# A change to a kernel

A Trainium2 kernel in Tile. Each change is traced through the code before it is run; then its result is given, and at the end why.

## The inputs

The reference program's inputs, by name, type and shape:

~~~text
L0_attn_x: float32 [4, 1024, 128]
L0_attn_W_in: float32 [128, 512]
L0_attn_conv_w: float32 [256, 4]
L0_attn_conv_b: float32 [256]
L0_attn_W_xproj: float32 [256, 40]
L0_attn_W_dt: float32 [8, 256]
L0_attn_b_dt: float32 [256]
L0_attn_A_log: float32 [256, 16]
L0_attn_D: float32 [256]
L0_attn_W_out: float32 [256, 128]
L0_ffn_wg: float32 [128, 8]
L0_ffn_w1: float32 [8, 128, 512]
L0_ffn_b1: float32 [8, 512]
L0_ffn_w2: float32 [8, 512, 128]
L0_ffn_b2: float32 [8, 128]
L1_attn_Wq: float32 [128, 128]
L1_attn_Wk: float32 [128, 128]
L1_attn_Wv: float32 [128, 128]
L1_attn_Wo: float32 [128, 128]
L1_attn_Wf1: float32 [128, 8]
L1_attn_Wf2: float32 [8, 128]
L1_attn_Wg1: float32 [128, 8]
L1_attn_Wg2: float32 [8, 128]
L1_attn_norm_weight: float32 [128]
L1_ffn_phi_w: float32 [2048, 128]
L1_ffn_phi_b: float32 [2048]
L1_ffn_expert_w: float32 [64, 128, 128]
L1_ffn_expert_b: float32 [64, 128]
~~~

## The kernel

This version passes the check below. Parts that the changes do not touch are left out, as marked.

~~~python
from contextlib import ExitStack
from types import SimpleNamespace
import concourse.bass as bass
import concourse.tile as tile
from concourse import mybir
from concourse._compat import with_exitstack
from concourse.masks import make_identity, make_upper_triangular
F32 = mybir.dt.float32
I32 = mybir.dt.int32
BF16 = mybir.dt.bfloat16
AF = mybir.ActivationFunctionType
ALU = mybir.AluOpType
AX = mybir.AxisListType
PSUM = bass.MemoryType.PSUM
DRAM = bass.MemoryType.DRAM
P = 128
B, S, D = 4, 1024, 128
T = B * S
NT = T // P
EPS = 1e-5
E, K, H, CAP = 8, 2, 512, 1024
NHC = H // P
NSLOT = E * CAP
NSB = NSLOT // P
DI, DS, DC, DR = 256, 16, 4, 8
# ... lines 26 to 31 stand in the diff
NH, HD = 16, 8
GO = 32
ENGINES = {
    mybir.EngineType.PE, mybir.EngineType.DVE, mybir.EngineType.Activation,
    mybir.EngineType.Pool,
}
COLS = {}
_n = 0
for _name, _w in (
    ("b1", E * NHC),
    ("conv_b", NC),
    ("b_dt", NC),
    ("D", NC),
    ("A_log", NC * DS),
    ("norm_w", 1),
):
    COLS[_name] = slice(_n, _n + _w)
    _n += _w
NCOLS = _n
@with_exitstack
def macaron_kernel(ctx: ExitStack, tc: tile.TileContext, a: dict, out: bass.AP):
    nc = tc.nc
    const = ctx.enter_context(tc.tile_pool(name="const", bufs=1))
    small = ctx.enter_context(tc.tile_pool(name="small", bufs=2))
    dram = ctx.enter_context(tc.tile_pool(name="dram", bufs=1, space=DRAM))
    x = const.tile([P, NT, D], F32, name="x")
    x_in = a["x"].rearrange("b (j p) d -> p (b j) d", p=P)
    for j in range(0, NT, 4):
        nc.sync.dma_start(out=x[:, j : j + 4, :], in_=x_in[:, j : j + 4, :])
    def load(name, shape, pool=const, eng=nc.scalar):
        t = pool.tile(shape, F32, name=name, tag=name)
        eng.dma_start(out=t, in_=a[name])
        return t
    cols = load("cols", [P, NCOLS])
    wg = load("wg", [D, E])
# ... lines 67 to 81 left out
    def ln_begin(tag):
        return (
            const.tile([P, NT, 2], F32, name=f"mv{tag}"),
            const.tile([P, NT], F32, name=f"rstd{tag}"),
            const.tile([P, NT], F32, name=f"nmr{tag}"),
# ... lines 87 to 95 left out
        )
    def ln_stats(ln, j0, n=4):
        ln_sums(ln, j0, n)
        ln_eps(ln, j0, n)
    def ln_pow(ln, j0, n=4):
        js = slice(j0, j0 + n)
        nc.gpsimd.tensor_tensor(
            ln[1][:, js], ln[1][:, js], half_t.to_broadcast([P, n]), ALU.pow
        )
    def ln_minus(ln, j0, n=4):
        mv, rstd, nmr = ln
        js = slice(j0, j0 + n)
        nc.vector.scalar_tensor_tensor(
            nmr[:, js], mv[:, js, 0], -1.0, rstd[:, js], ALU.mult, ALU.mult
        )
    def ln_root(ln, j0, n=4):
        ln_pow(ln, j0, n)
        ln_minus(ln, j0, n)
    def ln_group(ln, j0):
        ln_stats(ln, j0)
        ln_root(ln, j0)
    def ln_stats_act(ln, j0, n=4):
        mv, rstd, nmr = ln
        js = slice(j0, j0 + n)
        junk = small.tile([P, D], F32, name="junk")
# ... lines 121 to 126 stand in the diff
            )
        nc.scalar.activation(
            rstd[:, js], mv[:, js, 1], AF.Identity, bias=eps_t, scale=1.0 / D
        )
    def ln_root_pool(ln, j0, n=4):
        _, rstd, nmr = ln
        js = slice(j0, j0 + n)
        nc.gpsimd.tensor_tensor(
            rstd[:, js], rstd[:, js], half_t.to_broadcast([P, n]), ALU.pow
        )
        nc.gpsimd.tensor_tensor(nmr[:, js], nmr[:, js], rstd[:, js], ALU.mult)
    def ln_pieces(ln, j):
        yield
        ln_sums(ln, j, 2)
        yield
        ln_sums(ln, j + 2, 2)
        ln_eps(ln, j)
        yield
        ln_pow(ln, j)
        yield
        yield
        ln_minus(ln, j)
        yield
        yield
        yield
# ... lines 152 to 156 left out
    def moe_routes(tag, tp):
        xn_d = dram.tile([T, D], F32, name=f"xn_d{tag}")
# ... lines 159 to 172 left out
        rev = iota("rev", [P, E], [[-1, E]], base=E)
        p1 = iota("p1", [P, 1], [[0, 1]], base=1, mult=1)
        spare = iota("spare", [P, NSB], [[P, NSB]], base=K * T + 1, mult=1)
        keep = tp.tile([P, E, K * NT], F32, name="keep")
        nc.gpsimd.memset(keep, 1.0)
        nc.gpsimd.memset(keep[:, :, 0:1], 0.0)
        mask = tp.tile([P, E, 1 + K * NT], BF16, name="mask")
        nc.gpsimd.iota(
            mask[:, :, 0:1], [[CAP // P, E], [0, 1]], base=0, channel_multiplier=0,
            allow_small_or_imprecise_dtypes=True,
        )
        m = tp.tile([P, K, NT], F32, name="m")
        t1 = tp.tile([P, NT], F32, name="t1")
        end = tp.tile([P, K, NT], F32, name="end")
        sc = tp.tile([P, NT, E], F32, name="sc")
        eq = tp.tile([P, NT, E], F32, name="eq")
        xn_v = xn_d.rearrange("(j p) d -> p j d", p=P)
        lgs = tp.tile([P, NT, E], F32, name="lgs")
        def tiles(j, ln, eng, xp, ps, tag=None):
            xn = xp.tile([P, 4, D], F32, name="xr")
            for i in range(4):
                ln_apply(xn[:, i, :], j + i, ln)
            yield
            pt = ps.tile([P, 4, P], F32, name="pt", tag=tag or "pt")
            for i in range(4):
                nc.tensor.transpose(pt[:, i, :], xn[:, i, :], ident)
            yield
            eng.dma_start(out=xn_v[:, j : j + 4, :], in_=xn)
# ... lines 201 to 212 stand in the diff
            bc = [P, w, E]
            rev_b = rev.unsqueeze(1).to_broadcast(bc)
            s_, q_ = lg, eq[:, js, :]
            for k in range(K):
                o = 1 + k * NT + js.start
                mk = mask[:, :, o : o + w].rearrange("p e j -> p j e")
                nc.vector.tensor_reduce(m[:, k, js], s_, AX.X, ALU.max)
                nc.vector.tensor_tensor(
                    q_, s_, m[:, k, js].unsqueeze(2).to_broadcast(bc), ALU.is_equal
                )
                nc.vector.tensor_tensor(q_, q_, rev_b, ALU.mult)
                nc.vector.tensor_reduce(t1[:, js], q_, AX.X, ALU.max)
                t1_b = t1[:, js].unsqueeze(2).to_broadcast(bc)
                nc.vector.tensor_tensor(mk, rev_b, t1_b, ALU.is_equal)
                if k + 1 < K:
                    nc.vector.scalar_tensor_tensor(
                        sc[:, js, :], mk, -1e30, s_, ALU.mult, ALU.add
                    )
                    s_ = sc[:, js, :]
                nc.vector.tensor_scalar(
                    end[:, k, js], t1[:, js], -float(CAP), float((E + 1) * CAP),
                    ALU.mult, ALU.add,
                )
        def slots(src, dest, gate):
            with ExitStack() as s1:
                sp = s1.enter_context(tc.tile_pool(name=f"rslot{tag}", bufs=1))
                wk = s1.enter_context(tc.tile_pool(name=f"rwork{tag}", bufs=4))
                ps1 = s1.enter_context(tc.tile_pool(name=f"rps1{tag}", bufs=1, space=PSUM))
                colp = ps1.tile([P, P], F32, name="colp")
                nc.scalar.copy(colp, col)
                C = K * NT
                tot = ps1.tile([P, E * C], F32, name="tot")
                nc.tensor.matmul(tot, ones, mask[:, :, 0:C], start=True, stop=True)
                pre = ps1.tile([P, E * C], F32, name="pre")
                nc.tensor.matmul(pre, tri, mask[:, :, 1:], start=True, stop=True)
                pos = sp.tile([P, E * C], F32, name="pos")
# ... lines 249 to 252 left out
                pos3 = pos.rearrange("p (e c) -> p e c", e=E)
                nc.vector.tensor_tensor(pos3, pos3, mask[:, :, 1:], ALU.mult)
                slot = sp.tile([P, C], F32, name="slot")
                nc.vector.tensor_reduce(
                    slot, pos.rearrange("p (e c) -> p c e", e=E), AX.X, ALU.add
# ... lines 258 to 287 left out
                        hv[:, :, 0, :], hi, col[:, cs].unsqueeze(2).to_broadcast(hb), ALU.mult
                    )
                    nc.scalar.activation(hv[:, :, 1, :], hi, AF.Copy, scale=p1)
                    for i in range(W):
                        nc.tensor.matmul(
                            inv, lo[:, i, :], hv[:, i, :, :],
                            start=(c0 + i == 0), stop=(c0 + i == C - 1),
                        )
                none = sp.tile([P, NSB], F32, name="none")
                nc.vector.tensor_scalar(none, inv[:, 1, :], 0.0, None, ALU.is_equal)
                nc.vector.tensor_tensor(none, none, spare, ALU.mult)
                row = sp.tile([P, NSB], F32, name="row")
                nc.scalar.copy(row, inv[:, 1, :])
                nc.vector.scalar_tensor_tensor(
                    row, inv[:, 0, :], float(P), row, ALU.mult, ALU.add
                )
                nc.vector.scalar_tensor_tensor(dest, row, -1.0, none, ALU.add, ALU.add)
                nc.vector.tensor_scalar(src, dest, T - 1, None, ALU.bitwise_and)
                d = sp.tile([P, NT], F32, name="d")
                nc.gpsimd.tensor_tensor(d, m[:, 1, :], m[:, 0, :], ALU.subtract)
                nc.scalar.activation(d, d, AF.Exp)
                g1 = sp.tile([P, NT], F32, name="g1")
                nc.gpsimd.tensor_scalar(g1, d, 1.0, 2.0, ALU.add, ALU.mult)
                nc.vector.reciprocal(gate[:, 0, :], g1)
                nc.vector.tensor_tensor(gate[:, 1, :], gate[:, 0, :], d, ALU.mult)
# ... lines 313 to 319 stand in the diff
            wk = s1.enter_context(tc.tile_pool(name=f"ework{tag}", bufs=3))
            ps = s1.enter_context(tc.tile_pool(name=f"eps{tag}", bufs=2, space=PSUM))
            psh = s1.enter_context(tc.tile_pool(name=f"epsh{tag}", bufs=4, space=PSUM))
            NBLK = NSB // 4
            gs, dTs, hTs, eos = {}, {}, {}, {}
            spacer = wk.tile([P, 1], F32, name="spacer")
            def gather(c):
                gs[c] = gp.tile([P, D], F32, name="g")
                nc.gpsimd.indirect_dma_start(
                    out=gs[c], out_offset=None, in_=xn_d,
                    in_offset=bass.IndirectOffsetOnAxis(ap=src[:, c : c + 1], axis=0),
                )
            def scatter(c):
                d = nc.gpsimd.indirect_dma_start(
                    out=y2_d,
                    out_offset=bass.IndirectOffsetOnAxis(ap=dest[:, c : c + 1], axis=0),
                    in_=eos[c // 4][:, c % 4, :], in_offset=None,
                )
                tc.declare_no_dep(d.ins, group=f"rows{tag}", reason="rows of their own")
                tc.add_to_no_dep_group(f"rows{tag}", d.ins)
            def turn(blk):
                pt = ps.tile([P, 4, P], F32, name="pt")
                for i in range(4):
                    nc.tensor.transpose(pt[:, i, :], gs.pop(blk * 4 + i), ident)
                dTs[blk] = wk.tile([P, 4 * P], F32, name="dT")
                nc.vector.tensor_copy(dTs[blk], pt.rearrange("p i q -> p (i q)"))
            def hidden(blk):
                e = blk * 4 * P // CAP
                dT = dTs.pop(blk)
# ... lines 349 to 358 left out
            def output(blk):
                e = blk * 4 * P // CAP
                hT = hTs.pop(blk)
                po = ps.tile([P, 4, D], F32, name="po")
# ... lines 363 to 394 left out
    def combine(gate, ln, n=2, tag=None):
        y_v = y2_d[: K * T, :].rearrange("(k j p) d -> p k j d", k=K, p=P)
        ys = {}
        def bring(j, yp):
            if j < NT:
# ... lines 400 to 440 left out
    def mamba_layer(ln, ln_next, first, route, rxp):
        HB = 512
        NJ = HB // P
        bc_d = dram.tile([B, 2, 2, DS, HB], F32, name="bc_d")
        with ExitStack() as s:
            wp = s.enter_context(tc.tile_pool(name="mw", bufs=1))
            xp = s.enter_context(tc.tile_pool(name="mx", bufs=2))
            bp = s.enter_context(tc.tile_pool(name="mb", bufs=2))
            tp = s.enter_context(tc.tile_pool(name="mtmp", bufs=2))
            wk = s.enter_context(tc.tile_pool(name="mwork", bufs=4))
            ps = s.enter_context(tc.tile_pool(name="mps", bufs=1, space=PSUM))
            psb = s.enter_context(tc.tile_pool(name="mpsb", bufs=1, space=PSUM))
# ... lines 453 to 455 left out
            w_x = load("w_x", [P, NC, XO[2] + DS], wp)
# ... lines 457 to 459 left out
            nc.scalar.dma_start(
                out=cw.rearrange("p k c -> p (k c)"), in_=a["conv_wT"].partition_broadcast(P)
            )
            for k in range(DC):
                nc.vector.tensor_tensor(cw[:, k, :], cw[:, k, :], w_in[:, :DI], ALU.mult)
            def col(name, c):
                i = COLS[name].start + c
                return cols[:, i : i + 1]
            A = wp.tile([P, NC * DS], F32, name="A")
            nc.scalar.activation(A, cols[:, COLS["A_log"]], AF.Exp)
            nc.vector.tensor_scalar(A, A, -1.0, None, ALU.mult)
            dg = wp.tile([P, NC, P], F32, name="dg")
            for c in range(NC):
                nc.vector.tensor_scalar(dg[:, c, :], ident, col("D", c), None, ALU.mult)
            xTs = [wp.tile([P, DC - 1 + S], F32, name=f"xT{i}") for i in range(2)]
            for t in xTs:
                nc.gpsimd.memset(t[:, 0 : DC - 1], 0.0)
            def prologue(b, h, r, ps=ps, tag="mm"):
                r.update(b=b, h=h)
                xT = xTs[b % 2]
                o = DC - 1 + h * HB
                xns = []
                for i in range(NJ):
                    g = b * (S // P) + h * NJ + i
                    xn = wk.tile([P, D], F32, name="xn")
# ... lines 485 to 496 stand in the diff
                pu = None
                for q in range(2 * NC + 1):
                    old, c = pu, q % NC
                    if q > 0:
                        if q <= NC:
                            nc.scalar.activation(
                                uc[:, q - 1, :], old, AF.Identity, bias=col("conv_b", q - 1)
                            )
                        else:
                            nc.scalar.copy(zs[:, q - 1 - NC, :], old)
                    if q < 2 * NC:
                        pu = ps.tile([P, HB], F32, name="pu", tag=tag)
                    if q < NC:
                        for k in range(DC):
                            nc.tensor.matmul(
                                pu, cw[:, k, c * P : (c + 1) * P],
                                xT[:, k + h * HB : k + h * HB + HB],
                                start=(k == 0), stop=(k == DC - 1),
                            )
                    elif q < 2 * NC:
                        nc.tensor.matmul(
                            pu, w_in[:, q * P : (q + 1) * P], xT[:, o : o + HB],
                            start=True, stop=True,
                        )
# ... lines 521 to 524 left out
                dbc = r["dbc"] = bp.tile([XO[2] + DS, HB], F32, name="dbc")
                pp = ps.tile([P, HB], F32, name="pp", tag=tag)
                for c in range(NC):
                    nc.tensor.matmul(
                        pp[: XO[2] + DS, :], w_x[:, c, :], uc[:, c, :],
# ... lines 530 to 532 left out
                nc.scalar.copy(dbc, pp[: XO[2] + DS, :])
                for i in range(2):
                    nc.sync.dma_start(
                        out=bc_d[b, h, i], in_=dbc[XO[1 + i] : XO[1 + i] + DS, :]
# ... lines 537 to 542 left out
                for c in range(NC + 1):
# ... lines 544 to 549 left out
                        )
                    if c < NC:
                        pd = ps.tile([P, HB], F32, name="pd", tag=tag)
                        nc.tensor.matmul(
                            pd, w_dt[:, c * P : (c + 1) * P], dbc[:DR, :],
                            start=True, stop=True,
                        )
                    yield
                nc.scalar.activation(e, e, AF.Exp, scale=-1.0)
                w = tp.tile([P, HB, NC], F32, name="w")
                nc.scalar.activation(w, e, AF.Identity, bias=one_t)
                yield
                l = tp.tile([P, HB, NC], F32, name="l")
                nc.scalar.activation(l, w, AF.Ln)
                yield
                nc.vector.scalar_tensor_tensor(w, w, -1.0, e, ALU.add, ALU.subtract)
                nc.vector.tensor_tensor(l, l, w, ALU.subtract)
                yield
                nc.vector.tensor_tensor(delta, delta, l, ALU.add)
                nc.vector.tensor_tensor(
                    du, delta, uc.rearrange("p c t -> p t c"), ALU.mult
                )
                r.update(zs=zs, uc=uc, delta=delta, du=du)
                yield
            one_t = wp.tile([P, 1], F32, name="one_t")
# ... lines 575 to 580 stand in the diff
                    r["C", n // NG] = wk.tile([P, NG, HB], F32, name="Cs", bufs=3)
                    nc.sync.dma_start(
# ... lines 583 to 589 stand in the diff
                    )
                else:
                    r["B", n] = psb.tile([P, HB], F32, name="pb")
                    o = XO[1]
                    nc.tensor.matmul(
                        r["B", n],
                        ident[o : o + DS, o + n : o + n + 1].to_broadcast([DS, P]),
# ... lines 597 to 603 stand in the diff
                    ALU.mult,
                )
            def decay(r, n):
                for c in range(NC):
                    dA = r["dA", n, c] = psa.tile([P, HB], F32, name="dA")
                    nc.scalar.activation(
                        dA, r["delta"][:, :, c], AF.Exp,
                        scale=A[:, c * DS + n : c * DS + n + 1],
                    )
            def scan(r, n):
                b, h = r["b"], r["h"]
                dBu = r.pop(("dBu", n))
                hst = r["h", n] = wk.tile([P, HB, NC], F32, name="hst")
                for c in range(NC):
                    nc.vector.tensor_tensor_scan(
                        hst[:, :, c], r.pop(("dA", n, c)), dBu[:, :, c],
                        0.0 if h == 0 else carry[b][:, c, n : n + 1],
                        ALU.mult, ALU.add,
                    )
            def keep(r, n):
                b = r["b"]
                if r["h"] == 0:
                    if n == 0:
                        carry[b] = xp.tile([P, NC, DS], F32, name="carry")
                    nc.scalar.copy(carry[b][:, :, n], r["h", n][:, HB - 1, :])
# ... lines 629 to 635 stand in the diff
                if n == 0:
                    r["py"] = psy.tile([P, NC, HB], F32, name="py")
                    for c in range(NC):
                        nc.tensor.matmul(
                            r["py"][:, c, :], dg[:, c, :], r["uc"][:, c, :],
                            start=True, stop=False,
                        )
                hc = r.pop(("hc", n))
                for c in range(NC):
                    nc.tensor.matmul(
                        r["py"][:, c, :], ident, hc[:, :, c], start=False, stop=(n == DS - 1)
                    )
            def epilogue(r):
                zs = r["zs"]
                nc.vector.tensor_tensor(zs, zs, r["py"], ALU.mult)
                yield
                yield
                po = ps.tile([P, NJ, D], F32, name="po", tag="mm")
                for i in range(NJ):
                    for c in range(NC):
                        nc.tensor.matmul(
                            po[:, i, :], zs[:, c, i * P : (i + 1) * P], w_out[:, c, :],
                            start=(c == 0), stop=(c == NC - 1),
                        )
                yield
                jj = r["b"] * (S // P) + r["h"] * NJ
                nc.vector.tensor_tensor(
# ... lines 663 to 672 stand in the diff
            rs = [{} for _ in halves]
            units = [(i, n) for i in range(len(halves)) for n in range(DS)]
            def at(f, k):
                if 0 <= k < len(units):
                    f(rs[units[k][0]], units[k][1])
            with tc.manual_schedule(engines=ENGINES):
                bring, pieces = first
                for j in range(0, 16, 4):
                    bring(j, wk)
                run(pieces(0, wk))
                others = (_ for j in range(4, NT, 4) for _ in pieces(j, wk))
                for _ in prologue(*halves[0], rs[0], psa, "dA"):
                    for _ in range(3):
                        next(others, None)
                run(others)
                for k in range(3):
                    at(fetch, k)
                at(feed, 0)
                at(feed, 1)
                at(decay, 0)
                at(decay, 1)
                LEAD = 5
                ahead, old, behind = (iter(()) for _ in range(3))
                for k in range(-LEAD, len(units) + 7):
                    if k % DS == DS - LEAD and (k + LEAD) // DS + 1 < len(rs):
                        i = (k + LEAD) // DS + 1
                        old, ahead = ahead, prologue(*halves[i], rs[i])
                    if k < 0:
                        next(ahead, None)
# ... lines 702 to 719 stand in the diff
    def soft_weights(pool):
        phiN = load("phiT", [D, NS], pool)
        pbc = pool.tile([P, NSC], F32, name="pbc")
        flag = pool.tile([1, 1], I32, name="flag")
        with (
            tc.tile_pool(name="fold", bufs=2) as wk,
            tc.tile_pool(name="foldp", bufs=2, space=PSUM) as ps,
        ):
            pb = wk.tile([NSC, P], F32, name="pb", bufs=1)
            nc.scalar.dma_start(out=pb, in_=a["phib"].rearrange("(c p) -> c p", p=P))
            ones = wk.tile([P, P], F32, name="ones", bufs=1)
            nc.gpsimd.memset(ones, 1.0)
            n2 = wk.tile([P, NS // 512], F32, name="n2", bufs=1)
            for q in range(NS // 512):
                qs = slice(q * 512, (q + 1) * 512)
                sq = wk.tile([P, 512], F32, name="sq")
                nc.scalar.activation(sq, phiN[:, qs], AF.Square)
                pn = ps.tile([P, 512], F32, name="pn")
                nc.tensor.matmul(pn, ones, sq, start=True, stop=True)
                nc.vector.tensor_reduce(n2[:, q : q + 1], pn, AX.X, ALU.max)
                pr = ps.tile([P, 512], F32, name="pr")
                nc.tensor.matmul(
                    pr, ident[:, D - 1 : D].to_broadcast([P, P]), phiN[:, qs],
                    start=True, stop=True,
                )
                nc.vector.tensor_tensor(phiN[:, qs], pr, phiN[:, qs], ALU.subtract)
            pt = ps.tile([P, 512], F32, name="pt", tag="pn")
            nc.tensor.transpose(pt[:, :NSC], pb, ident[:NSC, :NSC])
            nc.scalar.copy(pbc, pt[:, :NSC])
# ... lines 749 to 753 left out
            pc = ps.tile([P, 512], F32, name="pc", tag="pr")
# ... lines 755 to 760 left out
            nc.scalar.activation(pb, pb, AF.Copy, scale=-1.0)
            pb_d = dram.tile([1, NS], F32, name="pb_d")
            nc.sync.dma_start(out=pb_d.rearrange("o (c p) -> (o c) p", p=P), in_=pb)
# ... lines 764 to 782 left out
    def soft_bounded(phiN, phiM, pbc, ew, eb, tag, ln, first=None, rest=None, after=None, last=False, yp=None):
# ... lines 784 to 786 left out
        NK = 2 * NT
# ... lines 788 to 791 left out
        with ExitStack() as s:
            sp = s.enter_context(tc.tile_pool(name=f"soft{tag}", bufs=1))
# ... lines 794 to 797 left out
            wk = s.enter_context(tc.tile_pool(name=f"swk{tag}", bufs=4))
            psl = s.enter_context(tc.tile_pool(name=f"spl{tag}", bufs=2, space=PSUM))
            psm = s.enter_context(tc.tile_pool(name=f"spm{tag}", bufs=4, space=PSUM))
            xT = sp.tile([P, T], F32, name="xT")
            nc.gpsimd.memset(xT[96:P, :], 1.0)
            yt = sp.tile([P, NSC, D], F32, name="yt")
            nmh = sp.tile([P, NT, 2], F32, name="nmh")
            nm = sp.tile([P, NT], F32, name="nm")
# ... lines 806 to 819 left out
            def take(g):
                nc.scalar.copy(
                    xT[: D - 1, g * TB : (g + 1) * TB], pts.pop(g)[: D - 1, :TB]
                )
            def logits(k):
                j, hf = divmod(k, 2)
                l = ls[k] = psl.tile([P, HS], F32, name="l", tag="l")
                for q in range(2):
                    o = hf * HS + q * 512
                    nc.tensor.matmul(
                        l[:, q * 512 : (q + 1) * 512], xT[:, j * P : (j + 1) * P],
                        phiN[:, o : o + 512], start=True, stop=True,
                    )
                nc.vector.tensor_reduce(nmh[:, j, hf : hf + 1], l, AX.X, ALU.min)
            def expo(k):
                j, hf = divmod(k, 2)
                exs[k] = ep.tile([P, NG, PS], F32, name="ex", tag="e")
                nc.scalar.activation(
                    exs[k].rearrange("p n s -> p (n s)"), ls.pop(k), AF.Exp,
# ... lines 839 to 844 left out
            def weigh(k):
                dms[k] = dp.tile([P, NG, PS], F32, name="dm", tag="d")
                nc.gpsimd.tensor_tensor(
                    dms[k], exs.pop(k), sms.pop(k).unsqueeze(2).to_broadcast([P, NG, PS]),
                    ALU.mult,
                )
            def spread(k):
                j, hf = divmod(k, 2)
                dmf = dms.pop(k).rearrange("p n s -> p (n s)")
                for q in range(2):
                    if j == 0:
                        px[hf * 2 + q] = psm.tile([P, 512], F32, name="px", tag="m")
                    nc.tensor.matmul(
                        px[hf * 2 + q], xns[j // 4][:, j % 4, :],
                        dmf[:, q * 512 : (q + 1) * 512],
                        start=(j == 0), stop=(j == NT - 1),
                    )
            def maxima(j0, n):
# ... lines 863 to 866 left out
                mr = wk.tile([NT, P], F32, name="mr", bufs=2)
                nc.scalar.copy(mr[:n, :], pt[:n, :P])
# ... lines 869 to 872 left out
                nc.sync.dma_start(out=xT[D - 1 : D, ts], in_=nm_d[:, ts])
            mids = [{} for _ in range(NQ)]
            def mid_a(q):
                r = mids[q]
                xs = ep.tile([P, 4, P], F32, name="xs", tag="e")
                nc.vector.tensor_scalar(
                    xs.rearrange("p i q -> p (i q)"), px.pop(q), -33000.0, 65000.0,
# ... lines 880 to 921 left out
            def clogits(u):
                t, c = divmod(u, CS)
                pl = pls[u] = psl.tile([P, 2, TB], F32, name="pl", tag="l")
                for i in range(2):
                    nc.tensor.matmul(
                        pl[:, i, :], phiM[:, (2 * c + i) * P : (2 * c + i + 1) * P],
                        xT[:, t * TB : (t + 1) * TB], start=True, stop=True,
                    )
            def cexpo(u):
                t, c = divmod(u, CS)
                pl = pls.pop(u)
# ... lines 933 to 947 left out
            def denom(t):
                pd = psm.tile([P, TB], F32, name="pd", tag="m")
                nc.tensor.matmul(
                    pd, smod.rearrange("p g s -> p (g s)"), accs.pop(t), start=True, stop=True
# ... lines 952 to 959 left out
            def mix(u):
                t, c = divmod(u, CS)
                if c == 0:
                    pys[t] = psm.tile([P, TB], F32, name="py", tag="m")
                L = Ls.pop(u)
# ... lines 965 to 969 left out
                if c == CS - 1:
                    yTs[t] = dp.tile([P, TB], F32, name="yT", tag="d")
                    nc.scalar.copy(yTs[t], pys.pop(t))
            def finish(t):
                po = psm.tile([P, 4, P], F32, name="po", tag="m")
                yT = yTs.pop(t)
# ... lines 976 to 986 left out
            with tc.manual_schedule(engines=ENGINES):
# ... lines 988 to 1000 left out
                others = (_ for j in range(8, NT, 4) for _ in pieces(j, yp))
                for k in range(NK + CS * NB + XL + 3):
                    next(others, None)
                    if k < NK:
                        logits(k)
                        expo(k)
                        g, r = divmod(k, 8)
                        if 4 * (g + 1) < NT:
# ... lines 1009 to 1013 left out
                        elif r == 4:
                            maxima(0, NT - 4)
                    u = k - NK
                    if u == 0:
                        maxima(NT - 4, 4)
# ... lines 1019 to 1040 left out
    def soft_layer(phiT, ew, eb, tag, ln, after=None, last=False):
        with ExitStack() as s:
            sp = s.enter_context(tc.tile_pool(name=f"soft{tag}", bufs=1))
            xT = sp.tile([P, T], F32, name="xT")
            nc.gpsimd.memset(xT[96:P, :], 1.0)
            yt = sp.tile([P, NSC, D], F32, name="yt")
            mp = sp.tile([P, NT, PS], F32, name="mp")
            smod = group_sum(sp)
            with ExitStack() as s1:
                mid = s1.enter_context(tc.tile_pool(name=f"smid{tag}", bufs=1))
                xs = mid.tile([P, NS], F32, name="xs")
                with ExitStack() as s2:
                    d1 = s2.enter_context(tc.tile_pool(name=f"sd{tag}", bufs=3))
                    xnp = s2.enter_context(tc.tile_pool(name=f"sxn{tag}", bufs=3))
                    psx = s2.enter_context(
                        tc.tile_pool(name=f"spsx{tag}", bufs=1, space=PSUM)
                    )
                    ps = s2.enter_context(
                        tc.tile_pool(name=f"sps{tag}", bufs=2, space=PSUM)
# ... lines 1060 to 1064 left out
                    for j0 in range(0, NT, 4):
                        xn = xnp.tile([P, 4, D], F32, name="xn")
                        pt = ps.tile([P, HS], F32, name="pt", tag="l")
# ... lines 1068 to 1073 left out
                        nc.scalar.copy(
                            xT[: D - 1, j0 * P : (j0 + 4) * P], pt[: D - 1, : 4 * P]
                        )
                        for i in range(4):
                            j = j0 + i
                            mh = d1.tile([P, 2, PS], F32, name="mh")
                            for hf in range(2):
                                l = ps.tile([P, HS], F32, name="l", tag="l")
                                for q in range(2):
                                    o = hf * HS + q * 512
                                    nc.tensor.matmul(
                                        l[:, q * 512 : (q + 1) * 512],
                                        xT[:, j * P : (j + 1) * P],
# ... lines 1087 to 1114 left out
                                for q in range(2):
                                    o = hf * HS + q * 512
                                    nc.tensor.matmul(
                                        px[:, o : o + 512], xn[:, i, :],
                                        dmf[:, q * 512 : (q + 1) * 512],
                                        start=(j == 0), stop=(j == NT - 1),
# ... lines 1121 to 1129 left out
                ps = s1.enter_context(tc.tile_pool(name=f"smps{tag}", bufs=2, space=PSUM))
                xt = mid.tile([P, NSC, D], F32, name="xt")
                smv = mid.tile([P, NSC, 2], F32, name="smv")
                for c in range(0, NSC, 4):
                    pt = ps.tile([P, 4, P], F32, name="pt")
# ... lines 1135 to 1138 left out
                    nc.scalar.copy(xt[:, c : c + 4, :], pt)
# ... lines 1140 to 1146 left out
                for c in range(0, NSC, 4):
                    pt = ps.tile([P, 4, P], F32, name="pt")
# ... lines 1149 to 1159 left out
                    pe = ps.tile([P, 4, D], F32, name="pe")
# ... lines 1161 to 1170 left out
            with ExitStack() as s1:
                lp = s1.enter_context(tc.tile_pool(name=f"sl{tag}", bufs=2))
                wk = s1.enter_context(tc.tile_pool(name=f"swk{tag}", bufs=2))
# ... lines 1174 to 1178 left out
                def logits(t):
                    ts = slice(t * TB, (t + 1) * TB)
                    mr = wk.tile([P, 4, 4, PS], F32, name="mr")
                    nc.vector.tensor_copy(
                        mr, mp[:, t * 4 : t * 4 + 4, :].unsqueeze(2).to_broadcast([P, 4, 4, PS])
                    )
                    pm = psm.tile([P, TB], F32, name="pm", tag="m")
                    for i in range(4):
                        nc.tensor.matmul(
                            pm[:, i * P : (i + 1) * P],
                            mr[:, i, :, :].rearrange("p g s -> p (g s)"),
                            ident, start=True, stop=True,
                        )
                    mb = wk.tile([P, TB], F32, name="mb")
                    nc.scalar.copy(mb, pm)
                    L = lp.tile([P, NSC, TB], F32, name="L")
                    acc = wk.tile([P, 2, TB], F32, name="acc")
                    for c in range(0, NSC, 2):
                        pl = psl.tile([P, 2, TB], F32, name="pl")
                        for i in range(2):
                            nc.tensor.matmul(
                                pl[:, i, :], phiT[:, (c + i) * P : (c + i + 1) * P],
                                xT[:, ts], start=True, stop=True,
                            )
                        L2 = L[:, c : c + 2, :]
                        nc.vector.tensor_tensor(
                            L2, pl, mb.unsqueeze(1).to_broadcast([P, 2, TB]), ALU.subtract
                        )
                        nc.scalar.activation(L2, L2, AF.Exp)
                        if c == 2:
                            nc.gpsimd.tensor_tensor(acc, L[:, 0:2, :], L2, ALU.add)
                        elif c > 2:
                            nc.gpsimd.tensor_tensor(acc, acc, L2, ALU.add)
                    return L, acc
                def mix(t, L, acc):
# ... lines 1214 to 1221 left out
                    py = psy.tile([P, TB], F32, name="py")
# ... lines 1223 to 1233 left out
                    nc.scalar.copy(yT, py)
# ... lines 1235 to 1245 left out
                held = logits(0)
                for t in range(T // TB):
                    ahead = logits(t + 1) if t + 1 < T // TB else None
                    mix(t, *held)
                    held = ahead
    def gla_layer(ln, ln_next):
        with ExitStack() as s:
            wp = s.enter_context(tc.tile_pool(name="gw", bufs=1))
            bp = s.enter_context(tc.tile_pool(name="gb", bufs=2))
            wk = s.enter_context(tc.tile_pool(name="gwork", bufs=2))
            ps = s.enter_context(tc.tile_pool(name="gps", bufs=2, space=PSUM))
# ... lines 1257 to 1284 left out
            ph = ps.tile([P, 4, P], F32, name="ph", tag="mm")
# ... lines 1286 to 1289 left out
            nc.scalar.copy(spread_w, ph[:, :2, :])
# ... lines 1291 to 1298 left out
            ph = ps.tile([P, 4, P], F32, name="ph", tag="mm")
# ... lines 1300 to 1304 left out
            nc.scalar.copy(hback, ph)
            nw = cols[:, COLS["norm_w"]]
            HB = 512
            NJ = HB // P
            NV = 2
            steps = [(p, i) for p in range(2) for i in range(0, HD // 2, NV)]
            halves = [(b, h) for b in range(B) for h in range(2)]
            NU = len(steps)
            rs = [{} for _ in halves]
            sts, qss, pvs = {}, {}, {}
            def prologue(u):
                r = rs[u]
                j0 = u * NJ
                pt = ps.tile([P, NJ, P], F32, name="pt", tag="mm")
                for i in range(NJ):
# ... lines 1320 to 1323 left out
                xT = bp.tile([P, HB], F32, name="xT")
                nc.scalar.copy(xT, pt.rearrange("p i q -> p (i q)"))
                yield
                qkv = r["qkv"] = bp.tile([P, 3, HB], F32, name="qkv")
                for i in range(2):
                    pq = ps.tile([P, HB], F32, name="pq", tag="mm")
                    nc.tensor.matmul(pq, wqkv[:, i, :], xT, start=True, stop=True)
                    nc.scalar.activation(qkv[:, i, :], pq, AF.Silu)
                yield
                pq = ps.tile([P, HB], F32, name="pq", tag="mm")
                nc.tensor.matmul(pq, wqkv[:, 2, :], xT, start=True, stop=True)
                nc.scalar.copy(qkv[:, 2, :], pq)
                p1 = ps.tile([P, HB], F32, name="p1", tag="mm")
                nc.tensor.matmul(p1[: GO + HD, :], wfg1, xT, start=True, stop=True)
                lr = bp.tile([GO + HD, HB], F32, name="lr")
                nc.scalar.copy(lr, p1[: GO + HD, :])
                yield
                fg = r["fg"] = bp.tile([P, 2, HB], F32, name="fg", bufs=3)
                for i, o in enumerate((0, GO)):
                    p2 = ps.tile([P, HB], F32, name="p2", tag="mm")
# ... lines 1344 to 1363 left out
            def scan(k):
                r = rs[k // NU]
                kv = pvs.pop(k)
# ... lines 1367 to 1380 left out
            def sums(k):
# ... lines 1382 to 1385 left out
                qs = qss.pop(k)
# ... lines 1387 to 1392 left out
            def epilogue(u):
# ... lines 1394 to 1400 left out
                pm = ps.tile([P, P], F32, name="pm", tag="mm")
# ... lines 1402 to 1410 left out
                pr = ps.tile([P, HB], F32, name="pr", tag="mm")
# ... lines 1412 to 1417 left out
                py = ps.tile([P, NJ, D], F32, name="py", tag="mm")
                for i in range(NJ):
# ... lines 1420 to 1423 left out
                nc.vector.tensor_tensor(
                    x[:, u * NJ : (u + 1) * NJ, :], x[:, u * NJ : (u + 1) * NJ, :], py, ALU.add
                )
                if u < 2:
                    ln_stats(ln_next, u * NJ)
                yield
            NK = NU * len(halves)
            with tc.manual_schedule(engines=ENGINES):
# ... lines 1432 to 1435 left out
                ahead, behind = iter(()), iter(())
                for k in range(NK + 6):
# ... lines 1438 to 1448 left out
                    next(ahead, None)
                    if k >= NU + 2 and k % NU == 2:
                        behind = epilogue(k // NU - 1)
                    next(behind, None)
    def moe_weights(pool):
        w1 = load("w1", [D, E, H], pool, nc.sync)
        w2 = load("w2", [P, E, NHC, D], pool, nc.sync)
        b2 = pool.tile([P, E, D], F32, name="b2")
        nc.sync.dma_start(
            out=b2.rearrange("p e d -> p (e d)"), in_=a["b2"].partition_broadcast(P)
        )
        return w1, w2, b2
    lns = [ln_begin(i) for i in range(6)]
    gates = [const.tile([P, K, NT], F32, name=f"gate{i}") for i in range(2)]
    src = const.tile([P, NSB], I32, name="src")
    dest = const.tile([P, NSB], I32, name="dest")
    for j in range(0, NT, 4):
        ln_group(lns[0], j)
    with tc.tile_pool(name="moewa", bufs=1) as wpool:
        weights = moe_weights(wpool)
        with tc.tile_pool(name="rtmpa", bufs=1) as tp:
            route = moe_routes("a", tp)
            with (
                tc.tile_pool(name="rxa", bufs=4) as xp,
                tc.tile_pool(name="rpsa", bufs=2, space=PSUM) as ps,
# ... lines 1474 to 1479 stand in the diff
        moe_experts(*weights, "a", route.xn_d, src, dest)
    spool = ctx.enter_context(tc.tile_pool(name="softw", bufs=1, side="right"))
    phiN, pbc, flag = soft_weights(spool)
    with tc.tile_pool(name="rtmpb", bufs=1, side="right") as tp:
        route = moe_routes("b", tp)
        with tc.tile_pool(name="rxb", bufs=1) as rxp:
            mamba_layer(lns[1], lns[2], combine(gates[0], lns[1], 4, "hst"), route, rxp)
        wpool = ctx.enter_context(ExitStack())
        weights = moe_weights(wpool.enter_context(tc.tile_pool(name="moewb", bufs=1)))
        route.slots(src, dest, gates[1])
    spool2 = ctx.enter_context(tc.tile_pool(name="softw2", bufs=1, side="right"))
    ew, eb = expert_weights(spool2)
    phiM = spool2.tile([D, NS], F32, name="phiM")
    nc.scalar.copy(phiM, phiN)
    mone = spool2.tile([1, 512], F32, name="mone")
    nc.vector.memset(mone, -1.0)
    nc.sync.dma_start(
        out=phiM[D - 1 : D, :].rearrange("o (r c) -> o r c", c=512),
        in_=mone.unsqueeze(1).to_broadcast([1, NS // 512, 512]),
    )
    moe_experts(*weights, "b", route.xn_d, src, dest)
    wpool.close()
    def behind_soft(soft):
        gla_layer(lns[4], lns[5])
        ln_root(lns[5], 0, 8)
# ... lines 1505 to 1508 left out
    with tc.If(bounded > 0) as cmp:
        def soft(*a_, **k_):
            soft_bounded(phiN, phiM, pbc, ew, eb, *a_, **k_)
        with tc.tile_pool(name="yb", bufs=2) as yp:
            soft("a", lns[3], combine(gates[1], lns[3]), after=after, yp=yp)
        behind_soft(soft)
    with cmp.Else():
        def soft(*a_, **k_):
            rest = k_.pop("rest", None)
            if rest:
                for j in range(8, NT, 4):
# ... lines 1520 to 1522 left out
        with tc.tile_pool(name="yc", bufs=2) as yp:
# ... lines 1524 to 1526 left out
            for j in range(0, NT, 4):
# ... lines 1528 to 1530 left out
def kernel(**inputs):
    import numpy as np
    import concourse.bacc as bacc
    from concourse.bass_utils import run_bass_kernel_spmd
# ... lines 1535 to 1555 left out
    w_x = np.zeros((DI, XO[2] + DS), np.float32)
    for o, f, n in ((XO[0], 0, DR), (XO[1], DR, DS), (XO[2], DR + DS, DS)):
        w_x[:, o : o + n] = i["L0_attn_W_xproj"][:, f : f + n]
    arrays = {
# ... lines 1560 to 1563 left out
        "w2": i["L0_ffn_w2"].reshape(E, NHC, P, D).transpose(2, 0, 1, 3),
# ... lines 1565 to 1589 left out
    out = nc.dram_tensor("out", (B, S, D), F32, kind="ExternalOutput").ap()
# ... lines 1591 to 1594 left out
~~~

## The check

Each version is built for the chip and then run in the instruction-level simulator with its race detector on. The run must end, and the outputs must be finite and agree with the reference within bounds. A version can fail by a data race, a semaphore race, a deadlock, NaN or inf, wrong values, a read of memory that it has not written, or a refusal by the build. The simulator fills memory that was never written with NaN and refuses most reads of bytes that still belong to an earlier tile. Tile gives a tile its slot at its first write; tiles of one tag take their slots in the order in which the code first writes them, while other ready work may be reordered; a deadlock over slots is found when the kernel is built.

## Change 1, to the kernel above

~~~diff
--- before.py
+++ after.py
@@ -26,6 +26,7 @@
 NC = DI // P
 XO = (0, 32, 64)
 POOL_STATES = frozenset(n for n in range(DS) if n * 6 % DS >= 6)
+LAST_STATES = frozenset(n for n in range(DS) if n * 10 % DS >= 10)
 NE, PS = 64, 32
 NS = NE * PS
 NSC = NS // P
@@ -121,6 +122,7 @@
         for j in range(j0, j0 + n):
             nc.scalar.activation(junk, x[:, j, :], AF.Copy, accum_out=mv[:, j, 0:1])
         nc.scalar.activation(nmr[:, js], mv[:, js, 0], AF.Copy, scale=-1.0 / D)
+        yield
         for j in range(j0, j0 + n):
             nc.scalar.activation(
                 junk, x[:, j, :], AF.Square, bias=nmr[:, j : j + 1], accum_out=mv[:, j, 1:2]
@@ -201,12 +203,14 @@
             xT = xp.tile([P, 4, P], F32, name="xrT")
             nc.scalar.copy(xT, pt)
             yield
-            lg = ps.tile([P, 4, E], F32, name="lg", tag=tag or "lg")
+            late.append((j, xT))
+        late = []
+        def logits(ps, tag):
+            j, xT = late.pop()
+            lg = ps.tile([P, 4, E], F32, name="lg", tag=tag)
             for i in range(4):
                 nc.tensor.matmul(lg[:, i, :], xT[:, i, :], wg, start=True, stop=True)
-            yield
-            nc.scalar.copy(lgs[:, j : j + 4, :], lg)
-            yield
+            return lambda: nc.scalar.copy(lgs[:, j : j + 4, :], lg)
         def top_two(j0, w):
             js = slice(j0, j0 + w)
             lg = lgs[:, js, :]
@@ -313,7 +317,9 @@
                 nc.vector.tensor_scalar(full, full, -1.0, 1.0, ALU.mult, ALU.add)
                 gate_f = gate.rearrange("p k j -> p (k j)")
                 nc.vector.tensor_tensor(gate_f, gate_f, full, ALU.mult)
-        return SimpleNamespace(xn_d=xn_d, tiles=tiles, top_two=top_two, slots=slots)
+        return SimpleNamespace(
+            xn_d=xn_d, tiles=tiles, logits=logits, top_two=top_two, slots=slots
+        )
     def moe_experts(w1, w2, b2, tag, xn_d, src, dest):
         with ExitStack() as s1:
             gp = s1.enter_context(tc.tile_pool(name=f"gath{tag}", bufs=20))
@@ -485,12 +491,12 @@
                     ln_apply(xn, g, ln)
                     xns.append(xn)
                 yield
-                yield
                 pt = ps.tile([P, NJ, P], F32, name="pt", tag=tag)
                 for i in range(NJ):
                     nc.tensor.transpose(pt[:, i, :], xns[i], ident)
                 yield
                 nc.scalar.copy(xT[:, o : o + HB], pt.rearrange("p i q -> p (i q)"))
+                yield
                 yield
                 zs = bp.tile([P, NC, HB], F32, name="zs", bufs=3)
                 uc = bp.tile([P, NC, HB], F32, name="uc")
@@ -575,6 +581,10 @@
             nc.gpsimd.memset(one_t, 1.0)
             NG = 4
             carry = {}
+            def is_last(r):
+                return r["b"] == B - 1 and r["h"] == 1
+            def by_pool(r, n):
+                return n in (LAST_STATES if is_last(r) else POOL_STATES)
             def fetch(r, n):
                 b, h = r["b"], r["h"]
                 if n % NG == 0:
@@ -583,7 +593,7 @@
                         out=r["C", n // NG],
                         in_=bc_d[b, h, 1, n : n + NG].partition_broadcast(P),
                     )
-                if n in POOL_STATES:
+                if by_pool(r, n):
                     r["B", n] = wk.tile([P, HB], F32, name="Bs")
                     nc.sync.dma_start(
                         out=r["B", n], in_=bc_d[b, h, 0, n].partition_broadcast(P)
@@ -597,7 +607,7 @@
                         r["dbc"][o : o + DS, :], start=True, stop=True,
                     )
             def feed(r, n):
-                eng = nc.gpsimd if n in POOL_STATES else nc.vector
+                eng = nc.gpsimd if by_pool(r, n) else nc.vector
                 dBu = r["dBu", n] = wk.tile([P, HB, NC], F32, name="dBu")
                 eng.tensor_tensor(
                     dBu, r["du"], r.pop(("B", n)).unsqueeze(2).to_broadcast([P, HB, NC]),
@@ -629,7 +639,8 @@
             def times_c(r, n):
                 hc = r["hc", n] = wk.tile([P, HB, NC], F32, name="hc", bufs=3)
                 Cs = r["C", n // NG][:, n % NG, :]
-                nc.gpsimd.tensor_tensor(
+                eng = nc.vector if is_last(r) and n == DS - 1 else nc.gpsimd
+                eng.tensor_tensor(
                     hc, r.pop(("h", n)), Cs.unsqueeze(2).to_broadcast([P, HB, NC]), ALU.mult
                 )
             def sums(r, n):
@@ -663,10 +674,13 @@
                     x[:, jj : jj + NJ, :], x[:, jj : jj + NJ, :], po, ALU.add
                 )
                 yield
-                ln_stats_act(ln_next, jj, NJ)
-                yield
-                ln_root_pool(ln_next, jj, NJ)
-                yield
+                if is_last(r):
+                    ln_stats(ln_next, jj, NJ)
+                else:
+                    yield from ln_stats_act(ln_next, jj, NJ)
+                yield
+                yield "late"
+                (ln_root if is_last(r) else ln_root_pool)(ln_next, jj, NJ)
                 yield
                 yield from route.tiles(jj, ln_next, nc.sync, rxp, ps, "mm")
             halves = [(b, h) for b in range(B) for h in range(2)]
@@ -702,18 +716,27 @@
                         continue
                     if k > DS and k % DS == 2:
                         behind = epilogue(rs[k // DS - 1])
+                    if k == len(units) + 2:
+                        route.top_two(0, NT - NJ)
                     at(fetch, k + 3)
+                    copy = None
+                    if k > DS and k % DS == DS - 1:
+                        copy = route.logits(psb, "pb")
                     at(scan, k)
-                    next(behind, None)
+                    late = next(behind, None)
                     at(keep, k)
                     at(decay, k + 2)
                     at(times_c, k - 1)
                     at(feed, k + 2)
                     at(sums, k - 2)
+                    if late:
+                        next(behind)
                     next(old, None)
                     next(ahead, None)
-                route.top_two(0, NT - NJ)
+                    if copy:
+                        copy()
                 run(behind)
+                route.logits(psb, "pb")()
                 route.top_two(NT - NJ, NJ)
     MAX_B = 8.0
     MAX_N2 = 2.0
@@ -1474,6 +1497,7 @@
             ):
                 for j in range(0, NT, 4):
                     run(route.tiles(j, lns[0], nc.scalar, xp, ps))
+                    route.logits(ps, "lg")()
                     if j % 8 == 4:
                         route.top_two(j - 4, 8)
             route.slots(src, dest, gates[0])
~~~

### Trace

1. Hunks in order.
- `LAST_STATES`: new constant. `n*10 % 16 >= 10` holds for n = 1, 3, 6, 9, 11, 14.
- `yield` in `ln_stats_act`: it becomes a generator; `junk`, `mv`, `nmr`, `rstd` unchanged.
- `tiles` ends at `late.append((j, xT))`; new `logits(ps, tag)` pops it, makes `lg` [128, 4, 8] F32 in PSUM, and returns the copy into `lgs`.
- Namespace gains `logits`.
- Mamba `prologue`: one `yield` moves from before the transposes to after the `xT` copy; tag "mm".
- `is_last`, `by_pool`.
- `fetch` and `feed` choose by `by_pool`: SBUF "Bs" with GpSimd, or PSUM "pb" with VectorE.
- `times_c`: VectorE for the last half, n = 15.
- `epilogue`: new yields, "late", `ln_stats`/`ln_root` for the last half.
- Main loop: `top_two(0, 28)` moves to k = 130; `logits(psb, "pb")` at k % 16 = 15; a final `logits` after `run(behind)`.
- Route "a": `route.logits(ps, "lg")()` after each `tiles`.

2. Route "a". `run(route.tiles(...))` appends (j, xT); `logits` pops it, and the lambda runs at once. Tag "lg", pool and shape are as before, and `top_two(j - 4, 8)` at j = 4 follows the copies for j = 0 and 4. The lambda's `j` is local to each `logits` call. `late = []` is bound before any generator runs, and the `late` of the mamba loop is another scope.

3. Is `ln_stats_act` called elsewhere without iteration? The only printed call is in `epilogue`, now under `yield from`. Lines 400 to 440, 976 to 986 and parts of 1505 to 1530 are left out.

4. Epilogue timing, half i < 7. It is created at k0 = 16(i+1)+2, and one `next` runs per trip.
- k0: `zs * py`. k0+1: empty. k0+2: `po` matmuls. k0+3: `x += po`.
- k0+4: sums and `nmr`. k0+5: squares and `rstd`. k0+6: returns "late", then `next(behind)` runs `ln_root_pool`.
- k0+7: `ln_apply` into `xn`. k0+8: `pt` transposes.
- k0+9: DMA, `xT` copy, yield. k0+10: `late.append`, generator ends.
k0+10 has k % 16 = 12. The pop stands at k % 16 = 15 with k > 16. Half 0: append at 28, pop at 31. Half 3: append at 76, pop at 79. Half 6: append at 124, pop at 127. Seven appends meet seven pops, and `late.pop()` never sees an empty list. k = 15 is excluded by `k > DS`. The `next(behind)` without default reaches the `yield` after the root, so no StopIteration arises.

5. Last half. The loop ends at k = 134. Epilogue 7 starts at 130: `zs * py` 130, `po` 132, `x` add 133, `ln_stats` 134. In the `is_last` branch it runs to the following `yield`. `run(behind)` then passes "late", runs `ln_root`, `tiles`, and appends j = 28. `route.logits(psb, "pb")()` pops it and writes `lgs[:, 28:32]` before `top_two(28, 4)`. `ln_stats` and `ln_root` are the pair `ln_group` uses, with n = NJ = 4; `ln_minus` writes `nmr` itself, so no value from the ScalarE variant is needed.

6. `top_two(0, 28)` at k = 130 reads `lgs[:, 0:28]`. Writers: `copy()` at k = 31, 47, ..., 127 for j = 0, 4, ..., 24. All seven are written earlier. `sums(127)` runs at k = 129, before `zs * py` at 130.

7. "xrT" in `rxp` has one slot. Half 0 writes it at k = 27 and the PE reads it at 31; the next write is at 43. Half 6 is read at 127, and half 7 writes after the loop. The longer life blocks nothing.

8. Tag "pb" has one slot. `psb.tile(..., name="pb")` takes tag "pb", and `lg` joins it at 128 bytes per partition, below one 2 KiB bank, so PSUM does not grow. `n*6 % 16 < 6` gives the PSUM states 0, 3, 6, 8, 11, 14. Unit u is fetched at k = u-3 and fed at k = u-2.
At k = 31: `fetch(34)` is n = 2, in `POOL_STATES`, so it uses SBUF. The previous "pb" tile is unit 32 (n = 0), fetched at 29 and fed at 30, so the slot is free for `lg`. `copy()` closes trip 31. At k = 32 `fetch(35)`, n = 3, needs the slot, and its freeing ScalarE copy is already written.

9. Does the last half collide? Its PSUM states are 0, 2, 4, 5, 7, 8, 10, 12, 13, 15. The pop at k = 111 is the one to test: `fetch(114)` is half 7, n = 2, not in `LAST_STATES`. So `r["B", 2] = psb.tile(...)` and its matmul are written first. Then `logits` writes `lg` under the same one-slot tag, so its four matmuls wait for B's release. B's reader is `feed(114)`, written at k = 112 on VectorE after `scan(112)`.

10. Follow that wait round. `lg` cannot take the slot until `feed(114)` ends. On ScalarE, `copy()` ends trip 111 and waits for `lg`. On VectorE `feed(114)` stands behind `scan(112)` and any epilogue or prologue work.
- `scan(112)` needs `dA` from `decay(112)` (trip 110) and `dBu` from `feed(112)` (trip 110), both earlier than the stalls.
- `scan(111)` needs `decay(111)` from trip 109.
- `feed(113)` at trip 111 is on GpSimd.
- `behind` ended at 108.
- The `hst` tile of `scan(112)` has four slots, freed by `times_c` and `keep` of unit 108.
- The `dBu` tile of `feed(114)` takes the slot freed by `scan(110)`.

11. Other VectorE work between trip 111 and `feed(114)`: `next(old)` and `next(ahead)` at trip 111. Prologue i starts at k = 16i - 21, so prologue 7 starts at 91, and none starts at 107, since i = 8 is not below 8. Its `delta` and `du` must be written before `feed(112)` at 110 reads `r["du"]`; the moved yield keeps the count, so its VectorE work precedes 111. `feed(114)` therefore depends on nothing behind the stalled PE matmuls or the stalled ScalarE copy. It runs, frees the slot, `lg` is written and copied. `fetch(115)`, n = 3, uses SBUF; `fetch(116)` at 113 follows the copy. The stall at 111 is a delay, not a cycle. At k = 127 `fetch(130)` is out of range.

12. Consecutive PSUM states in the last half: units n = 4, 5. `fetch(n=5)` is written at the top of the trip in which `feed(n=4)` follows on VectorE; the PE waits, and before `feed` on VectorE that trip has `scan`, whose `dA` came earlier, and the epilogue's `zs * py`, whose last `sums` was written in the trip before. The same holds for n = 7, 8, with `x += po` and the `po` matmuls of the trip before in place of `zs * py` and `sums`, and for 12, 13 with `scan` alone. The PE's `sums` of that trip stand behind the wait and are not needed by `feed`.

13. Legality. GpSimd `feed` reads "Bs" in SBUF only, since `fetch` and `feed` use one predicate on the same `r`. `fetch(112)` at 109 reads `r["b"]`, set at 91. VectorE `times_c` reads `hst` and `Cs`, both SBUF from partition 0.

14. The "mm" slot with the moved yield. Prologue starts at k % 16 = 11: `pt` is now written at 12 and copied at 13. The epilogue's `pt` is written at 10 and copied at 11, and `lg` has left "mm". From the printed yields, the old pattern after the `xT` copy keeps its trip numbers. The epilogue's `po` stays at k0+2 and k0+3, and its `pt` stays at 10 and 11. The prologue's remaining yields at lines 521 to 549 are partly left out. Counting: copy at 13, empty 14, `pu` over five trips 15 to 3, `pp` near 6, `pd` and its readers near 7 to 9; the final reader precedes trip 10 on this count, which cannot be fixed exactly.

15. Weighing. Every `lgs` column is written before `top_two`, each pop has its append, and engines and memories are legal. The riskiest access is `lg` at k = 111, queued behind unit 114's "pb" tile; `at(feed, k + 2)` at k = 112 frees it without needing anything stalled. The "mm" overlap of step 14 is the remaining doubt and would appear as a build deadlock. The forecast is a pass.

Verdict before the run: it passes the check (chance of passing: 72 in 100).

### Result

The version passed the check.

## Why change 1 passed

A near version read memory that it had not written, or went out of bounds:

~~~text
RuntimeError: Attempt to read data for sbuf tensor nmr2_97 (id: 21) accessed memory that's uninitialized
~~~

From that version to this one:

~~~diff
--- before.py
+++ after.py
@@ -681,5 +681,5 @@
                 yield
                 yield "late"
-                ln_root_pool(ln_next, jj, NJ)
+                (ln_root if is_last(r) else ln_root_pool)(ln_next, jj, NJ)
                 yield
                 yield from route.tiles(jj, ln_next, nc.sync, rxp, ps, "mm")
~~~

The easiest place to break is the layer norm of the last half, `jj` = 28. The rule comes from the code: the statistics routine and the root routine must be a matched pair, because they split the writing of `nmr` differently. `ln_stats_act` writes it first, in `nc.scalar.activation(nmr[:, js], mv[:, js, 0], AF.Copy, scale=-1.0 / D)`, and `ln_root_pool` then reads it in place: `nc.gpsimd.tensor_tensor(nmr[:, js], nmr[:, js], rstd[:, js], ALU.mult)`. That write protects `ln_root_pool` in halves 0 to 6. The last half takes `ln_stats` instead, so it needs `ln_root`, whose `ln_minus` forms `nmr` from `mv` and `rstd` without reading it. The line `(ln_root if is_last(r) else ln_root_pool)(ln_next, jj, NJ)` makes that choice.

The near version calls `ln_root_pool` after `ln_stats`. Its message reports an uninitialized read of `nmr2_97`, which matches `nmr{tag}` of `lns[2]`, passed as `ln_next`. The message names no instruction; the one line that differs puts `ln_root_pool` on columns 28 to 31, and its only read of `nmr` is the GpSimd multiply. The bodies of `ln_sums` and `ln_eps` are left out, and the message indicates that they do not write `nmr`. On a chip the multiply would likely take stale SBUF bytes (not run).

The one-slot tag "pb" also holds: at k = 111 `lg` waits for unit 114's tile, which `at(feed, k + 2)` frees at k = 112.

The trace in hindsight. Step 5 decided it: it matched `ln_stats` with `ln_root` and noted that `ln_minus` writes `nmr` itself, which is the line the near version lacks. Step 15 ranked the "pb" wait and the "mm" overlap above it and did not name it.

Three steps rested on left-out lines. Step 3 could not exclude another caller of `ln_stats_act`. Step 11 did not count the yields, some of which are left out, and took the end of prologue 7's VectorE work from the read of `r["du"]` by `feed(112)` and from the moved yield keeping the count. Step 14 guessed the trips of `pp` and `pd`. The result settles the slot doubts of steps 11 and 14, since the build found no deadlock, and shows no fault from step 3's doubt in the simulator. The chip is not run.

To carry over. When a change gives one iteration a different first stage of a two-stage routine, list which buffers each first stage writes and check that the second stage chosen for that iteration reads in place only buffers that its own first stage wrote.
